# A change to a kernel

A Trainium2 kernel in raw Bass. Each change is traced through the code before it is run; then its result is given, and at the end why.

## The inputs

The reference program's inputs, by name, type and shape:

~~~text
x: float32 [2, 256, 512]
ctx_4096: float32 [2, 512, 512]
g_xattn: float32 [1]
g_ffn: float32 [1]
L0_xattn_x1_scale: float32 [1]
L0_xattn_x1_zp: float32 [1]
L0_xattn_x2_scale: float32 [1]
L0_xattn_x2_zp: float32 [1]
L0_ffn_w_gate: float32 [1376, 512]
L0_ffn_w_up: float32 [1376, 512]
L0_ffn_w_down: float32 [512, 1376]
~~~

## The kernel

This version passes the check below.

~~~python
from contextlib import ExitStack
import concourse.bass as bass
from concourse import mybir
F32 = mybir.dt.float32
BF16 = mybir.dt.bfloat16
F16 = mybir.dt.float16
I16 = mybir.dt.int16
ALU = mybir.AluOpType
ACT = mybir.ActivationFunctionType
AX_X = mybir.AxisListType.X
P = 128
F16_ZERO = 1536.0
ROUND = 1.5 * 2.0**23 + 0x6600
QMID = 128.0
LEVELS = 127.0
LN_EPS = 1e-5
CLIP = 1e-5
ROW1 = 32
def gated_layer(nc, x, ctx, w_gate_t, w_up_t, w_down_t, params, out):
    B, S, H = x.shape
    K = ctx.shape[1]
    I = w_gate_t.shape[1]
    T = B * S // P
    TB = S // P
    C = H // P
    KC = K // P
    NB = -(-I // P)
    LAST = I - (NB - 1) * P
    IP = NB * P
    G = 3
    GW = -(-I // G)
    R = 5
    LOT = 6
    group = [(j * GW, min(I, (j + 1) * GW)) for j in range(G)]
    W_COUNT = float(I * H)
    assert K == H and H == 512 and LAST % 32 == 0 and TB == 2
    WARM = [20, 0, 10, 5, 6, 6]
    down_part = [(0, 4), (4, 8), (8, NB)]
    with ExitStack() as stack:
        def sb(name, shape, dt):
            return stack.enter_context(nc.sbuf_tensor(name, shape, dt))
        def psum(name, shape, dt):
            return stack.enter_context(nc.psum_tensor(name, shape, dt))
        def sem(name):
            return stack.enter_context(nc.semaphore(name))
        prm = sb("prm", [P, 6], F32)
        gates = sb("gates", [P, 2], F32)
        inv_s = sb("inv_s", [P, 2], F32)
        mid_z = sb("mid_z", [P, 2], F32)
        neg_d = sb("neg_d", [P, 2], F32)
        k_dd = sb("k_dd", [P, 1], F32)
        c_attn = sb("c_attn", [P, 2], F32)
        xs = sb("xs", [P, T, H], F32)
        xq32 = sb("xq32", [P, T, H], F32)
        xq16 = sb("xq16", [P, T, H], BF16)
        ctx32 = sb("ctx32", [P, B, KC, H], F32)
        ctxq = sb("ctxq", [P, B, KC, H], BF16)
        p1t = sb("p1t", [P, C, T * P], BF16)
        x2t = sb("x2t", [P, C, T * P], BF16)
        rank_l = sb("rank_l", [ROW1 + 1, T * P], F32)
        rank_r = sb("rank_r", [ROW1 + 1, B, H], F32)
        wg32 = sb("wg32", [P, C, I], F32)
        wu32 = sb("wu32", [P, C, I], F32)
        wd32 = sb("wd32", [P, NB, H], F32)
        wgq = sb("wgq", [P, C, I], BF16)
        wuq = sb("wuq", [P, C, I], BF16)
        wdq = sb("wdq", [P, NB, H], BF16)
        relu_sq = sb("relu_sq", [P, T, I], F32)
        prod = sb("prod", [P, 2, IP], F32)
        prod_t = sb("prod_t", [P, 2, NB, P], BF16)
        junk_c = sb("junk_c", [P, 1], F32)
        eps_c = sb("eps_c", [P, 1], F32)
        round_c = sb("round_c", [P, 1], F32)
        id_bf = sb("id_bf", [P, P], BF16)
        id_f16 = sb("id_f16", [P, P], F16)
        ones_bf = sb("ones_bf", [P, ROW1 + 1], BF16)
        ones_32 = sb("ones_32", [P, P], F32)
        zeros = sb("zeros", [P, 512], BF16)
        stats = sb("stats", [P, 2, T, 6], F32)
        mv = sb("mv", [P, 2, T, 2], F32)
        ln = sb("ln", [P, 2, 8, T], F32)
        amax = sb("amax", [P, T], F32)
        isx = sb("isx", [P, T], F32)
        gated_f = sb("gated_f", [P, T], F32)
        gq = sb("gq", [P, 4, T], F32)
        c_out = sb("c_out", [P, T], F32)
        part = sb("part", [P, 3, C], F32)
        wmean = sb("wmean", [P, 3], F32)
        winv = sb("winv", [P, 3], F32)
        w_gu = sb("w_gu", [P, 2], F32)
        k_down = sb("k_down", [P, 1], F32)
        ring = [psum(f"ring{i}", [P, 512], F32) for i in range(R)]
        bank_t = [psum(f"bank_t{i}", [P, 1024], F16) for i in range(2)]
        bank_o = psum("bank_o", [P, 512], F32)
        row_bank = ring[T]
        def turned(t, dt):
            return bank_t[t % 2][:].bitcast(dt)[:, 0:C * P]
        prm_in = sem("prm_in")
        x_in = [sem(f"x_in{b}") for b in range(B)]
        ctx_in = [sem(f"ctx_in{i}") for i in range(2 * B)]
        w_in = [[sem(f"w{n}_in{i}") for i in range(C if n < 2 else len(down_part))] for n in range(3)]
        out_done = sem("out_done")
        consts_ready = sem("consts_ready")
        zeros_ready = sem("zeros_ready")
        pool_step = sem("pool_step")
        tanh_ready = sem("tanh_ready")
        prm_ready = sem("prm_ready")
        dve_step = sem("dve_step")
        var_ready = sem("var_ready")
        root_ready = sem("root_ready")
        norm1_ready = sem("norm1_ready")
        x_rounded = sem("x_rounded")
        x_rounded_act = sem("x_rounded_act")
        ctx_rounded_act = sem("ctx_rounded_act")
        ctx_rounded_pool = sem("ctx_rounded_pool")
        ctxq_ready = sem("ctxq_ready")
        xq_ready = sem("xq_ready")
        turned_ready = sem("turned_ready")
        p1t_ready = sem("p1t_ready")
        rows_ready = sem("rows_ready")
        rank_ready = sem("rank_ready")
        attn_ready = sem("attn_ready")
        x1_ready = sem("x1_ready")
        centred = sem("centred")
        x2_rounded = sem("x2_rounded")
        turned2_ready = sem("turned2_ready")
        x2t_ready = sem("x2t_ready")
        part_ready = sem("part_ready")
        total_ready = sem("total_ready")
        winv_ready = sem("winv_ready")
        w_rounded = [sem(f"w{n}_rounded") for n in range(3)]
        w_rounded_act = [sem(f"w{n}_rounded_act") for n in range(2)]
        wq_ready = [sem(f"w{n}q_ready") for n in range(3)]
        gate_ready = sem("gate_ready")
        relu_ready = sem("relu_ready")
        square_act = sem("square_act")
        square_dve = sem("square_dve")
        up_ready = sem("up_ready")
        prod_ready = sem("prod_ready")
        pscale_ready = sem("pscale_ready")
        prod_rounded = sem("prod_rounded")
        prod_turned = sem("prod_turned")
        prod_t_ready = sem("prod_t_ready")
        down_ready = sem("down_ready")
        out_ready = sem("out_ready")
        x_dram = x.rearrange("b (t p) h -> p b t h", p=P)
        out_dram = out.rearrange("b (t p) h -> p (b t) h", p=P)
        ctx_dram = ctx.rearrange("b (c p) n -> b p c n", p=P)
        gu_dram = [w.rearrange("(c p) i -> c p i", p=P) for w in (w_gate_t, w_up_t)]
        gu_32, gu_q = (wg32, wu32), (wgq, wuq)
        w_q16 = [w[:].bitcast(I16) for w in (wgq, wuq, wdq)]
        def piece(view, n, j):
            if n < 2:
                return view[:, :, group[j][0]:group[j][1]]
            return view[:, down_part[j][0]:down_part[j][1], :]
        def half_ctx(i):
            return i // 2, slice((i % 2) * KC // 2, (i % 2 + 1) * KC // 2)
        def blocks_of_lot(h):
            return (0, LOT) if h == 0 else (LOT, NB)
        round_on = [["dve", "act", "dve"], ["dve", "act", "dve"], ["pool", "pool", "pool"]]
        sum_on = [["act"] * 4, ["act", "act", "dve", "act"], ["act"] * 3]
        def rounded_before(n, j):
            return round_on[n][:j + 1].count(round_on[n][j])
        def round_weights(eng, n, j):
            return eng.tensor_scalar(piece(w_q16[n], n, j), piece((wg32, wu32, wd32)[n], n, j),
                                     winv[:, n:n + 1], 0.0, ALU.mult, ALU.add)
        def summed(n, i):
            if n < 2:
                return gu_32[n][:, i, :], gu_q[n][:, i, :]
            lo, hi = down_part[i]
            return wd32[:, lo:hi, :], wdq[:, lo:hi, :]
        def weights_landed(eng, n, i):
            eng.wait_ge(w_in[n][i], 32 if (n, i) == (2, len(down_part) - 1) else 16)
        block = stack.enter_context(nc.Block())
        @block.sync
        def _(sp):
            for b in range(B):
                sp.dma_start(xs[:, b * TB:(b + 1) * TB, :], x_dram[:, b]).then_inc(x_in[b], 16)
            for i in range(2 * B):
                b, rows = half_ctx(i)
                sp.dma_start(ctx32[:, b, rows, :], ctx_dram[b][:, rows, :]).then_inc(ctx_in[i], 16)
            for n in range(2):
                for c in range(C):
                    sp.dma_start(gu_32[n][:, c, :], gu_dram[n][c]).then_inc(w_in[n][c], 16)
            full = w_down_t[0:(NB - 1) * P].rearrange("(n p) h -> p n h", p=P)
            for i, (lo, hi) in enumerate(down_part):
                end = min(hi, NB - 1)
                sp.dma_start(wd32[:, lo:end, :], full[:, lo:end, :]).then_inc(w_in[2][i], 16)
            sp.dma_start(wd32[0:LAST, NB - 1, :], w_down_t[(NB - 1) * P:I, :]).then_inc(w_in[2][-1], 16)
            for t in range(T):
                sp.wait_ge(out_ready, t + 1)
                sp.dma_start(out_dram[:, t, :], xs[:, t, :]).then_inc(out_done, 16)
            sp.wait_ge(out_done, 16 * T)
        @block.gpsimd
        def _(pool):
            g = nc.gpsimd
            g.memset(eps_c[:], LN_EPS)
            g.memset(round_c[:], ROUND)
            g.memset(part[:], 0.0)
            g.memset(ones_bf[:], 1.0)
            g.memset(id_bf[:], 0.0)
            g.memset(id_f16[:], 0.0)
            g.memset(rank_l[:], 0.0)
            g.memset(rank_r[:], 0.0)
            g.memset(ones_32[:], 1.0).then_inc(pool_step, 1)
            pool.wait_ge(pool_step, 1)
            for eye in (id_bf, id_f16):
                last = g.affine_select(out=eye[:], in_=eye[:], compare_op=ALU.not_equal, fill=1.0, base=0,
                                       pattern=[[-1, P]], channel_multiplier=1)
            last.then_inc(pool_step, 1)
            pool.wait_ge(pool_step, 2)
            g.memset(rank_l[0:1, :], 1.0).then_inc(pool_step, 1)
            pool.wait_ge(pool_step, 3)
            g.memset(rank_r[ROW1:ROW1 + 1], 1.0).then_inc(pool_step, 1)
            pool.wait_ge(pool_step, 4)
            g.memset(wd32[LAST:P, NB - 1, :], 0.0).then_inc(pool_step, 1)
            pool.wait_ge(pool_step, 5)
            for i in range(2):
                last = g.memset(prod[:, i, I:IP], ROUND)
            last.then_inc(consts_ready, 1)
            pool.wait_ge(prm_ready, 1)
            for i in (1, 3):
                b, rows = half_ctx(i)
                pool.wait_ge(ctx_in[i], 16)
                g.tensor_scalar(ctxq[:, b, rows, :].bitcast(I16), ctx32[:, b, rows, :], inv_s[:, 1:2],
                                neg_d[:, 1:2], ALU.mult, ALU.add).then_inc(ctx_rounded_pool, 1)
            for j in range(len(down_part)):
                if j == 0:
                    pool.wait_ge(winv_ready, 3)
                round_weights(g, 2, j).then_inc(w_rounded[2], 1)
        @block.scalar
        def _(act):
            s = nc.scalar
            act.dma_start(prm[:], params.partition_broadcast(P)).then_inc(prm_in, 16)
            act.wait_ge(prm_in, 16)
            s.activation(gates[:], prm[:, 0:2], ACT.Tanh).then_inc(tanh_ready, 1)
            act.wait_ge(consts_ready, 1)
            s.activation(junk_c[:], eps_c[:], ACT.Sqrt)
            def sum_weights(n, i):
                weights_landed(act, n, i)
                src, dst = summed(n, i)
                s.activation(dst, src, ACT.Abs, accum_out=part[:, n, i:i + 1]).then_inc(part_ready, 1)
            def round_ctx(i):
                b, rows = half_ctx(i)
                act.wait_ge(ctx_in[i], 16)
                s.activation(ctxq[:, b, rows, :].bitcast(I16), ctx32[:, b, rows, :], ACT.Identity,
                             bias=neg_d[:, 1:2], scale=inv_s[:, 1:2]).then_inc(ctx_rounded_act, 1)
            def rank_rows(b):
                act.wait_ge(rows_ready, b + 1)
                r1 = slice(ROW1, ROW1 + 1)
                s.activation(rank_l[r1, b * S:(b + 1) * S], bank_o[r1, 0:S], ACT.Identity,
                             bias=k_dd[r1, :], scale=mid_z[r1, 1:2])
                s.activation(rank_r[0:1, b, :], row_bank[0:1, :], ACT.Identity,
                             scale=mid_z[0:1, 0:1]).then_inc(rank_ready, 1)
            def centre(b):
                act.wait_ge(var_ready, b + 2)
                sl = slice(b * TB, (b + 1) * TB)
                s.activation(ln[:, 1, 1, sl], ln[:, 1, 0, sl], ACT.Sqrt).then_inc(root_ready, 1)
                for t in range(b * TB, (b + 1) * TB):
                    s.activation(xq32[:, t, :], xs[:, t, :], ACT.Identity,
                                 bias=ln[:, 1, 2, t:t + 1]).then_inc(centred, 1)
            def gate_relu(t):
                for j, (lo, hi) in enumerate(group):
                    use = t * G + j
                    act.wait_ge(gate_ready, use + 1)
                    s.activation(relu_sq[:, t, lo:hi], ring[use % R][:, 0:hi - lo],
                                 ACT.Relu).then_inc(relu_ready, 1)
            def gate_square(t):
                act.wait_ge(relu_ready, (t + 1) * G)
                s.activation(relu_sq[:, t, :], relu_sq[:, t, :], ACT.Square).then_inc(square_act, 1)
            def round_gate_up(n, j):
                act.wait_ge(winv_ready, n + 1)
                s.activation(piece(w_q16[n], n, j), piece(gu_32[n], n, j), ACT.Copy,
                             scale=winv[:, n:n + 1]).then_inc(w_rounded_act[n], 1)
            def round_product(t):
                act.wait_ge(pscale_ready, t + 1)
                s.activation(prod[:, t % 2, 0:I], prod[:, t % 2, 0:I], ACT.Identity,
                             bias=round_c[:], scale=gq[:, 2, t:t + 1]).then_inc(prod_rounded, 1)
            def keep_product(t, h):
                act.wait_ge(prod_turned, 2 * t + h + 1)
                if h == 0 and t >= 2:
                    act.wait_ge(down_ready, t - 1)
                lo, hi = blocks_of_lot(h)
                s.activation(prod_t[:, t % 2, lo:hi, :],
                             bank_t[h][:, 0:(hi - lo) * P].rearrange("p (n q) -> p n q", q=P),
                             ACT.Copy, bias=-F16_ZERO).then_inc(prod_t_ready, 1)
            act.wait_ge(var_ready, 1)
            s.activation(ln[:, 0, 1, :], ln[:, 0, 0, :], ACT.Sqrt).then_inc(root_ready, 1)
            act.wait_ge(prm_ready, 1)
            round_ctx(0)
            act.wait_ge(norm1_ready, 1)
            for t in range(TB, T):
                s.activation(xq16[:, t, :].bitcast(I16), xs[:, t, :], ACT.Identity,
                             bias=ln[:, 0, 6, t:t + 1], scale=ln[:, 0, 5, t:t + 1]).then_inc(x_rounded_act, 1)
            round_ctx(2)
            sum_weights(0, 0)
            rank_rows(0)
            rank_rows(1)
            sum_weights(0, 1)
            centre(0)
            sum_weights(0, 2)
            centre(1)
            sum_weights(0, 3)
            round_gate_up(0, 1)
            sum_weights(1, 0)
            gate_relu(0)
            sum_weights(1, 1)
            gate_relu(1)
            sum_weights(1, 3)
            gate_relu(2)
            round_gate_up(1, 1)
            sum_weights(2, 0)
            gate_relu(3)
            gate_square(2)
            sum_weights(2, 1)
            gate_square(3)
            sum_weights(2, 2)
            for t in range(T):
                round_product(t)
                keep_product(t, 0)
                keep_product(t, 1)
        @block.vector
        def _(dve):
            v = nc.vector
            steps = [0]
            def mark(ins):
                steps[0] += 1
                ins.then_inc(dve_step, 1)
                return steps[0]
            def link(ins):
                dve.wait_ge(dve_step, mark(ins))
            def stats_of(m, t):
                return mark(v.bn_stats(stats[:, m, t, :], xs[:, t, :]))
            v.memset(zeros[:], 0.0).then_inc(zeros_ready, 1)
            dve.wait_ge(x_in[0], 16)
            for t in range(TB):
                stats_of(0, t)
            dve.wait_ge(prm_in, 16)
            v.reciprocal(inv_s[:], prm[:, 2:4])
            v.tensor_scalar(neg_d[:], prm[:, 4:6], -QMID, None, ALU.add)
            mids = mark(v.tensor_scalar(mid_z[:], prm[:, 4:6], -1.0, QMID, ALU.mult, ALU.add))
            s1s2 = mark(v.tensor_scalar(c_attn[:, 0:1], prm[:, 2:3], prm[:, 3:4], None, ALU.mult))
            dve.wait_ge(dve_step, mids)
            v.tensor_scalar(k_dd[:], mid_z[:, 0:1], mid_z[:, 1:2], float(K), ALU.mult, ALU.mult)
            dve.wait_ge(tanh_ready, 1)
            dve.wait_ge(dve_step, s1s2)
            v.tensor_tensor(c_attn[:, 1:2], c_attn[:, 0:1], gates[:, 0:1], ALU.mult).then_inc(prm_ready, 1)
            dve.wait_ge(x_in[1], 16)
            for t in range(TB, T):
                last = stats_of(0, t)
            dve.wait_ge(dve_step, last)
            for t in range(T):
                last = v.bn_aggr(mv[:, 0, t, :], stats[:, 0, t, :])
            link(last)
            def newton(m, sl, between=()):
                w = ln[:, m, :, sl]
                between = list(between)
                def step(ins):
                    n = mark(ins)
                    if between:
                        between.pop(0)()
                    dve.wait_ge(dve_step, n)
                step(v.reciprocal(w[:, 1], w[:, 1]))
                step(v.tensor_tensor(w[:, 3], w[:, 0], w[:, 1], ALU.mult))
                step(v.tensor_tensor(w[:, 3], w[:, 3], w[:, 1], ALU.mult))
                step(v.tensor_scalar(w[:, 3], w[:, 3], -0.5, 1.5, ALU.mult, ALU.add))
                step(v.tensor_tensor(w[:, 3], w[:, 3], w[:, 1], ALU.mult))
            every = slice(0, T)
            v.tensor_scalar(ln[:, 0, 0, :], mv[:, 0, :, 1], LN_EPS, None, ALU.add).then_inc(var_ready, 1)
            dve.wait_ge(root_ready, 1)
            newton(0, every)
            link(v.tensor_scalar(ln[:, 0, 5, :], ln[:, 0, 3, :], inv_s[:, 0:1], None, ALU.mult))
            link(v.tensor_tensor(ln[:, 0, 4, :], ln[:, 0, 5, :], mv[:, 0, :, 0], ALU.mult))
            v.tensor_scalar(ln[:, 0, 6, :], ln[:, 0, 4, :], -1.0, neg_d[:, 0:1], ALU.mult,
                            ALU.add).then_inc(norm1_ready, 1)
            dve.wait_ge(norm1_ready, 1)
            def round_x(t):
                v.tensor_scalar(xq16[:, t, :].bitcast(I16), xs[:, t, :], ln[:, 0, 5, t:t + 1],
                                ln[:, 0, 6, t:t + 1], ALU.mult, ALU.add).then_inc(x_rounded, 1)
            def clip_x(t):
                if t < TB:
                    dve.wait_ge(x_rounded, t + 1)
                else:
                    dve.wait_ge(x_rounded_act, t - TB + 1)
                v.tensor_scalar(xq16[:, t, :], xq16[:, t, :].bitcast(I16), -QMID, QMID - 1.0, ALU.max,
                                ALU.min).then_inc(xq_ready, 1)
            def clip_ctx(i):
                b, rows = half_ctx(i)
                dve.wait_ge((ctx_rounded_act, ctx_rounded_pool)[i % 2], i // 2 + 1)
                v.tensor_scalar(ctxq[:, b, rows, :], ctxq[:, b, rows, :].bitcast(I16), -QMID, QMID - 1.0,
                                ALU.max, ALU.min).then_inc(ctxq_ready, 1)
            def keep_p1t(t):
                dve.wait_ge(turned_ready, t + 1)
                v.tensor_copy(p1t[:, :, t * P:(t + 1) * P],
                              turned(t, BF16).rearrange("p (c q) -> p c q", q=P)).then_inc(p1t_ready, 1)
            def first_residual(t):
                dve.wait_ge(attn_ready, t + 1)
                v.scalar_tensor_tensor(out=xs[:, t, :], in0=ring[t][:], scalar=c_attn[:, 1:2],
                                       in1=xs[:, t, :], op0=ALU.mult, op1=ALU.add).then_inc(x1_ready, 1)
            def x1_stats(t):
                dve.wait_ge(x1_ready, t + 1)
                return stats_of(1, t)
            def x1_moments(b, stats_done):
                sl = slice(b * TB, (b + 1) * TB)
                dve.wait_ge(dve_step, stats_done)
                for t in range(b * TB, (b + 1) * TB):
                    last = v.bn_aggr(mv[:, 1, t, :], stats[:, 1, t, :])
                link(last)
                v.tensor_scalar(ln[:, 1, 2, sl], mv[:, 1, sl, 0], -1.0, None, ALU.mult)
                v.tensor_scalar(ln[:, 1, 0, sl], mv[:, 1, sl, 1], LN_EPS, None, ALU.add).then_inc(var_ready, 1)
            def x1_amax(t):
                dve.wait_ge(centred, t + 1)
                return mark(v.tensor_reduce(amax[:, t:t + 1], xq32[:, t, :], AX_X, ALU.max,
                                            apply_absolute_value=True))
            def x1_scales(b):
                sl = slice(b * TB, (b + 1) * TB)
                w = ln[:, 1, :, sl]
                link(v.tensor_tensor(w[:, 4], amax[:, sl], w[:, 3], ALU.mult))
                link(v.tensor_scalar(w[:, 4], w[:, 4], CLIP, None, ALU.max))
                link(v.reciprocal(w[:, 5], w[:, 4]))
                link(v.scalar_tensor_tensor(out=w[:, 6], in0=w[:, 5], scalar=LEVELS, in1=w[:, 3],
                                            op0=ALU.mult, op1=ALU.mult))
                v.tensor_scalar(isx[:, sl], w[:, 4], 1.0 / LEVELS, None, ALU.mult)
                for t in range(b * TB, (b + 1) * TB):
                    v.tensor_scalar(xq32[:, t, :], xq32[:, t, :], ln[:, 1, 6, t:t + 1], ROUND, ALU.mult,
                                    ALU.add).then_inc(x2_rounded, 1)
            def keep_x2t(t):
                dve.wait_ge(turned2_ready, t + 1)
                v.tensor_scalar(x2t[:, :, t * P:(t + 1) * P],
                                turned(t, F16).rearrange("p (c q) -> p c q", q=P), -F16_ZERO, None,
                                ALU.add).then_inc(x2t_ready, 1)
            def sum_weights(n, i):
                weights_landed(dve, n, i)
                v.tensor_reduce(part[:, n, i:i + 1], summed(n, i)[0],
                                AX_X, ALU.add, apply_absolute_value=True).then_inc(part_ready, 1)
            def weight_scale(n):
                dve.wait_ge(total_ready, n + 1)
                one = slice(n, n + 1)
                link(v.reduce_sum(wmean[:, one], bank_o[:, n * C:(n + 1) * C], AX_X))
                link(v.tensor_scalar(wmean[:, one], wmean[:, one], 1.0 / W_COUNT, CLIP, ALU.mult, ALU.max))
                v.reciprocal(winv[:, one], wmean[:, one]).then_inc(winv_ready, 1)
                dve.wait_ge(winv_ready, n + 1)
            def round_piece(n, j):
                round_weights(v, n, j).then_inc(w_rounded[n], 1)
            def clip_piece(n, j):
                dve.wait_ge(w_rounded_act[n] if round_on[n][j] == "act" else w_rounded[n], rounded_before(n, j))
                v.tensor_scalar(piece((wgq, wuq, wdq)[n], n, j), piece(w_q16[n], n, j), -1.0, 1.0, ALU.max,
                                ALU.min).then_inc(wq_ready[n], 1)
            def quantise_gate_up(n):
                round_piece(n, 0)
                clip_piece(n, 0)
                round_piece(n, 2)
                clip_piece(n, 1)
                clip_piece(n, 2)
            def gate_square(t):
                dve.wait_ge(relu_ready, (t + 1) * G)
                v.tensor_tensor(relu_sq[:, t, :], relu_sq[:, t, :], relu_sq[:, t, :],
                                ALU.mult).then_inc(square_dve, 1)
            for t in range(TB):
                round_x(t)
            for t in range(TB):
                clip_x(t)
            clip_ctx(0)
            for t in range(TB):
                keep_p1t(t)
            clip_ctx(1)
            for t in range(TB, T):
                clip_x(t)
            for t in range(TB, T):
                keep_p1t(t)
            clip_ctx(2)
            clip_ctx(3)
            for t in range(TB):
                first_residual(t)
            for t in range(TB):
                last = x1_stats(t)
            x1_moments(0, last)
            for t in range(TB, T):
                first_residual(t)
            dve.wait_ge(root_ready, 2)
            last = []
            newton(1, slice(0, TB), [lambda: last.append(x1_stats(2)), lambda: last.append(x1_stats(3)),
                                     lambda: x1_amax(0), lambda: last.append(x1_amax(1))])
            dve.wait_ge(dve_step, last[-1])
            x1_moments(1, last[1])
            x1_scales(0)
            for t in range(TB):
                keep_x2t(t)
            dve.wait_ge(root_ready, 3)
            newton(1, slice(TB, T), [lambda: x1_amax(2), lambda: last.append(x1_amax(3))])
            dve.wait_ge(dve_step, last[-1])
            x1_scales(1)
            for t in range(TB, T):
                keep_x2t(t)
            weight_scale(0)
            quantise_gate_up(0)
            sum_weights(1, 2)
            gate_square(0)
            weight_scale(1)
            quantise_gate_up(1)
            gate_square(1)
            link(v.tensor_scalar(w_gu[:, 0:1], wmean[:, 0:1], wmean[:, 0:1], wmean[:, 1:2], ALU.mult, ALU.mult))
            link(v.tensor_tensor(gated_f[:], isx[:], isx[:], ALU.mult))
            link(v.scalar_tensor_tensor(out=gated_f[:], in0=gated_f[:], scalar=w_gu[:, 0:1], in1=isx[:],
                                        op0=ALU.mult, op1=ALU.mult))
            def gated_product(t, j):
                lo, hi = group[j]
                use = t * G + j
                dve.wait_ge(up_ready, use + 1)
                if j == 0:
                    dve.wait_ge(square_dve if t < TB else square_act, t % TB + 1)
                    if t >= 2:
                        dve.wait_ge(prod_turned, 2 * (t - 1))
                v.tensor_tensor(prod[:, t % 2, lo:hi], ring[(T * G + use) % R][:, 0:hi - lo],
                                relu_sq[:, t, lo:hi], ALU.mult).then_inc(prod_ready, 1)
            def product_amax(t):
                dve.wait_ge(prod_ready, (t + 1) * G)
                return mark(v.tensor_reduce(gq[:, 0, t:t + 1], prod[:, t % 2, 0:I], AX_X, ALU.max,
                                            apply_absolute_value=True))
            def product_scale(t, between):
                one = slice(t, t + 1)
                n = mark(v.tensor_scalar(gq[:, 0, one], gq[:, 0, one], gated_f[:, one], CLIP, ALU.mult, ALU.max))
                between[0]()
                dve.wait_ge(dve_step, n)
                n = mark(v.reciprocal(gq[:, 1, one], gq[:, 0, one]))
                between[1]()
                dve.wait_ge(dve_step, n)
                v.tensor_scalar(gq[:, 2, one], gq[:, 1, one], gated_f[:, one], LEVELS, ALU.mult,
                                ALU.mult).then_inc(pscale_ready, 1)
            def down_factor(t):
                return mark(v.tensor_scalar(c_out[:, t:t + 1], gq[:, 0, t:t + 1], k_down[:, 0:1], None, ALU.mult))
            def second_residual(t):
                dve.wait_ge(down_ready, t + 1)
                v.scalar_tensor_tensor(out=xs[:, t, :], in0=bank_o[:], scalar=c_out[:, t:t + 1],
                                       in1=xs[:, t, :], op0=ALU.mult, op1=ALU.add).then_inc(out_ready, 1)
            def nothing():
                pass
            for j in range(G):
                gated_product(0, j)
            dve.wait_ge(dve_step, product_amax(0))
            product_scale(0, [lambda: gated_product(1, 0), lambda: gated_product(1, 1)])
            gated_product(1, 2)
            dve.wait_ge(dve_step, product_amax(1))
            product_scale(1, [lambda: gated_product(2, 0), lambda: gated_product(2, 1)])
            weight_scale(2)
            gated_product(2, 2)
            k_done = mark(v.tensor_scalar(k_down[:], wmean[:, 2:3], gates[:, 1:2], 1.0 / LEVELS, ALU.mult,
                                          ALU.mult))
            dve.wait_ge(dve_step, k_done)
            factor = [down_factor(0), down_factor(1)]
            clip_piece(2, 0)
            clip_piece(2, 1)
            dve.wait_ge(dve_step, product_amax(2))
            product_scale(2, [lambda: clip_piece(2, 2), nothing])
            factor.append(down_factor(2))
            for j in range(G):
                gated_product(3, j)
            dve.wait_ge(dve_step, factor[-1])
            second_residual(0)
            dve.wait_ge(dve_step, product_amax(3))
            product_scale(3, [nothing, nothing])
            second_residual(1)
            dve.wait_ge(dve_step, down_factor(3))
            second_residual(2)
            second_residual(3)
        @block.tensor
        def _(pe):
            m = nc.tensor
            def turn_x(t):
                pe.wait_ge(xq_ready, t + 1)
                if t >= 2:
                    pe.wait_ge(p1t_ready, t - 1)
                o = turned(t, BF16)
                for c in range(C):
                    last = m.transpose(o[:, c * P:(c + 1) * P], xq16[:, t, c * P:(c + 1) * P], id_bf[:])
                last.then_inc(turned_ready, 1)
            def turn_x1(t):
                pe.wait_ge(x2_rounded, t + 1)
                if t >= 2:
                    pe.wait_ge(x2t_ready, t - 1)
                o = turned(t, F16)
                low = xq32[:, t, :].bitcast(F16).rearrange("p (h two) -> p h two", two=2)
                for c in range(C):
                    last = m.transpose(o[:, c * P:(c + 1) * P], low[:, c * P:(c + 1) * P, 0], id_f16[:])
                last.then_inc(turned2_ready, 1)
            def row_sums(b):
                for c in range(C):
                    m.matmul(bank_o[0:ROW1 + 1, 0:S], ones_bf[:], p1t[:, c, b * S:(b + 1) * S],
                             start=(c == 0), stop=(c == C - 1))
                for c in range(KC):
                    last = m.matmul(row_bank[0:ROW1 + 1, :], ones_bf[:], ctxq[:, b, c, :],
                                    start=(c == 0), stop=(c == KC - 1))
                last.then_inc(rows_ready, 1)
            def attend(t):
                b = t // TB
                tok = slice(t * P, (t + 1) * P)
                pe.wait_ge(p1t_ready, t + 1)
                for c in range(KC):
                    if t % TB == 0 and c % 2 == 0:
                        pe.wait_ge(ctxq_ready, 2 * b + c // 2 + 1)
                    m.matmul(ring[t][:], p1t[:, c, tok], ctxq[:, b, c, :], start=(c == 0), stop=False)
            def attend_rank(t):
                pe.wait_ge(rank_ready, t // TB + 1)
                m.matmul(ring[t][:], rank_l[:, t * P:(t + 1) * P], rank_r[:, t // TB, :], start=False,
                         stop=True).then_inc(attn_ready, 1)
            def weight_total(n):
                pe.wait_ge(part_ready, (C, 2 * C, 2 * C + len(down_part))[n])
                m.matmul(bank_o[:, n * C:(n + 1) * C], ones_32[:], part[:, n, :], start=True,
                         stop=True).then_inc(total_ready, 1)
            def project(n, t):
                if n == 0:
                    pe.wait_ge(x2t_ready, t + 1)
                for j, (lo, hi) in enumerate(group):
                    use = (n * T + t) * G + j
                    if use < R:
                        pe.wait_ge(x1_ready, min(use + 1, T))
                    elif use - R < T * G:
                        pe.wait_ge(relu_ready, use - R + 1)
                    else:
                        pe.wait_ge(prod_ready, use - R - T * G + 1)
                    if t == 0:
                        pe.wait_ge(wq_ready[n], j + 1)
                    for c in range(C):
                        last = m.matmul(ring[use % R][:, 0:hi - lo], x2t[:, c, t * P:(t + 1) * P],
                                        gu_q[n][:, c, lo:hi], start=(c == 0), stop=(c == C - 1))
                    last.then_inc((gate_ready, up_ready)[n], 1)
            def turn_product(t):
                pe.wait_ge(prod_rounded, t + 1)
                low = prod[:, t % 2, :].bitcast(F16).rearrange("p (i two) -> p i two", two=2)
                for h in range(2):
                    if t >= 1:
                        pe.wait_ge(prod_t_ready, 2 * (t - 1) + h + 1)
                    lo, hi = blocks_of_lot(h)
                    for i in range(lo, hi):
                        last = m.transpose(bank_t[h][:, (i - lo) * P:(i - lo + 1) * P],
                                           low[:, i * P:(i + 1) * P, 0], id_f16[:])
                    last.then_inc(prod_turned, 1)
            def down(t):
                if t >= 1:
                    pe.wait_ge(out_ready, t)
                for i in range(NB):
                    if t == 0 and i in [lo for lo, _ in down_part]:
                        pe.wait_ge(wq_ready[2], [lo for lo, _ in down_part].index(i) + 1)
                    if i in (0, LOT):
                        pe.wait_ge(prod_t_ready, 2 * t + 1 + (i == LOT))
                    last = m.matmul(bank_o[:], prod_t[:, t % 2, i, :], wdq[:, i, :], start=(i == 0),
                                    stop=(i == NB - 1))
                last.then_inc(down_ready, 1)
            def keep_warm(bank, n):
                for _ in range(n):
                    m.matmul(bank[:], zeros[:, 0:P], zeros[:], start=True, stop=True)
            pe.wait_ge(zeros_ready, 1)
            keep_warm(ring[0], WARM[0])
            pe.wait_ge(consts_ready, 1)
            for t in range(TB):
                turn_x(t)
            keep_warm(ring[0], WARM[1])
            for t in range(TB, T):
                turn_x(t)
            for b in range(B):
                for t in range(b * TB, (b + 1) * TB):
                    attend(t)
                row_sums(b)
                for t in range(b * TB, (b + 1) * TB):
                    attend_rank(t)
            keep_warm(row_bank, WARM[2])
            for t in range(TB):
                turn_x1(t)
            keep_warm(row_bank, WARM[3])
            for t in range(TB, T):
                turn_x1(t)
            pe.wait_ge(x2t_ready, T)
            weight_total(0)
            keep_warm(row_bank, WARM[4])
            for t in range(T):
                project(0, t)
            weight_total(1)
            keep_warm(bank_t[0][:].bitcast(F32), WARM[5])
            project(1, 0)
            project(1, 1)
            weight_total(2)
            project(1, 2)
            turn_product(0)
            project(1, 3)
            down(0)
            for t in range(1, T):
                turn_product(t)
                down(t)
def kernel(x, ctx_4096, g_xattn, g_ffn, L0_xattn_x1_scale, L0_xattn_x1_zp, L0_xattn_x2_scale,
           L0_xattn_x2_zp, L0_ffn_w_gate, L0_ffn_w_up, L0_ffn_w_down):
    import numpy as np
    import concourse.bacc as bacc
    from concourse.bass_utils import run_bass_kernel_spmd
    scalars = [g_xattn, g_ffn, L0_xattn_x1_scale, L0_xattn_x2_scale, L0_xattn_x1_zp, L0_xattn_x2_zp]
    arrays = {
        "x": np.ascontiguousarray(x),
        "ctx": np.ascontiguousarray(ctx_4096),
        "w_gate_t": np.ascontiguousarray(np.asarray(L0_ffn_w_gate).T),
        "w_up_t": np.ascontiguousarray(np.asarray(L0_ffn_w_up).T),
        "w_down_t": np.ascontiguousarray(np.asarray(L0_ffn_w_down).T),
        "params": np.concatenate([np.asarray(a).reshape(1) for a in scalars]),
    }
    nc = bacc.Bacc("TRN2", target_bir_lowering=False, num_devices=1)
    args = [nc.dram_tensor(name, a.shape, mybir.dt.from_np(a.dtype), kind="ExternalInput").ap()
            for name, a in arrays.items()]
    out = nc.dram_tensor("out", arrays["x"].shape, F32, kind="ExternalOutput").ap()
    gated_layer(nc, *args, out)
    return run_bass_kernel_spmd(nc, [arrays], core_ids=[0]).results[0]["out"]
~~~

## The check

Each version is built for the chip and then run in the instruction-level simulator with its race detector on. The run must end, and the outputs must be finite and agree with the reference within bounds. A version can fail by a data race, a semaphore race, a deadlock, NaN or inf, wrong values, a read of memory that it has not written, or a refusal by the build. The simulator fills memory that was never written with NaN and refuses most reads of bytes that still belong to an earlier tile.

## Change 1, to the kernel above

~~~diff
--- before.py
+++ after.py
@@ -15,7 +15,6 @@
 LEVELS = 127.0
 LN_EPS = 1e-5
 CLIP = 1e-5
-ROW1 = 32
 def gated_layer(nc, x, ctx, w_gate_t, w_up_t, w_down_t, params, out):
     B, S, H = x.shape
     K = ctx.shape[1]
@@ -34,7 +33,7 @@
     group = [(j * GW, min(I, (j + 1) * GW)) for j in range(G)]
     W_COUNT = float(I * H)
     assert K == H and H == 512 and LAST % 32 == 0 and TB == 2
-    WARM = [20, 0, 10, 5, 6, 6]
+    WARM = [34, 4, 8, 5, 6, 4]
     down_part = [(0, 4), (4, 8), (8, NB)]
     with ExitStack() as stack:
         def sb(name, shape, dt):
@@ -48,8 +47,10 @@
         inv_s = sb("inv_s", [P, 2], F32)
         mid_z = sb("mid_z", [P, 2], F32)
         neg_d = sb("neg_d", [P, 2], F32)
-        k_dd = sb("k_dd", [P, 1], F32)
         c_attn = sb("c_attn", [P, 2], F32)
+        c_mid = sb("c_mid", [P, 2], F32)
+        c_kdd = sb("c_kdd", [P, 1], F32)
+        tok_rest = sb("tok_rest", [P, T], F32)
         xs = sb("xs", [P, T, H], F32)
         xq32 = sb("xq32", [P, T, H], F32)
         xq16 = sb("xq16", [P, T, H], BF16)
@@ -57,8 +58,6 @@
         ctxq = sb("ctxq", [P, B, KC, H], BF16)
         p1t = sb("p1t", [P, C, T * P], BF16)
         x2t = sb("x2t", [P, C, T * P], BF16)
-        rank_l = sb("rank_l", [ROW1 + 1, T * P], F32)
-        rank_r = sb("rank_r", [ROW1 + 1, B, H], F32)
         wg32 = sb("wg32", [P, C, I], F32)
         wu32 = sb("wu32", [P, C, I], F32)
         wd32 = sb("wd32", [P, NB, H], F32)
@@ -73,7 +72,7 @@
         round_c = sb("round_c", [P, 1], F32)
         id_bf = sb("id_bf", [P, P], BF16)
         id_f16 = sb("id_f16", [P, P], F16)
-        ones_bf = sb("ones_bf", [P, ROW1 + 1], BF16)
+        ones_bf = sb("ones_bf", [P, P], BF16)
         ones_32 = sb("ones_32", [P, P], F32)
         zeros = sb("zeros", [P, 512], BF16)
         stats = sb("stats", [P, 2, T, 6], F32)
@@ -92,7 +91,7 @@
         ring = [psum(f"ring{i}", [P, 512], F32) for i in range(R)]
         bank_t = [psum(f"bank_t{i}", [P, 1024], F16) for i in range(2)]
         bank_o = psum("bank_o", [P, 512], F32)
-        row_bank = ring[T]
+        col_bank = [bank_o, ring[T]]
         def turned(t, dt):
             return bank_t[t % 2][:].bitcast(dt)[:, 0:C * P]
         prm_in = sem("prm_in")
@@ -117,8 +116,11 @@
         xq_ready = sem("xq_ready")
         turned_ready = sem("turned_ready")
         p1t_ready = sem("p1t_ready")
-        rows_ready = sem("rows_ready")
-        rank_ready = sem("rank_ready")
+        col_sums = sem("col_sums")
+        row_sums = sem("row_sums")
+        tok_rest_ready = sem("tok_rest_ready")
+        rest_ready = sem("rest_ready")
+        x_rest_ready = sem("x_rest_ready")
         attn_ready = sem("attn_ready")
         x1_ready = sem("x1_ready")
         centred = sem("centred")
@@ -200,8 +202,6 @@
             g.memset(ones_bf[:], 1.0)
             g.memset(id_bf[:], 0.0)
             g.memset(id_f16[:], 0.0)
-            g.memset(rank_l[:], 0.0)
-            g.memset(rank_r[:], 0.0)
             g.memset(ones_32[:], 1.0).then_inc(pool_step, 1)
             pool.wait_ge(pool_step, 1)
             for eye in (id_bf, id_f16):
@@ -209,12 +209,8 @@
                                        pattern=[[-1, P]], channel_multiplier=1)
             last.then_inc(pool_step, 1)
             pool.wait_ge(pool_step, 2)
-            g.memset(rank_l[0:1, :], 1.0).then_inc(pool_step, 1)
+            g.memset(wd32[LAST:P, NB - 1, :], 0.0).then_inc(pool_step, 1)
             pool.wait_ge(pool_step, 3)
-            g.memset(rank_r[ROW1:ROW1 + 1], 1.0).then_inc(pool_step, 1)
-            pool.wait_ge(pool_step, 4)
-            g.memset(wd32[LAST:P, NB - 1, :], 0.0).then_inc(pool_step, 1)
-            pool.wait_ge(pool_step, 5)
             for i in range(2):
                 last = g.memset(prod[:, i, I:IP], ROUND)
             last.then_inc(consts_ready, 1)
@@ -224,6 +220,9 @@
                 pool.wait_ge(ctx_in[i], 16)
                 g.tensor_scalar(ctxq[:, b, rows, :].bitcast(I16), ctx32[:, b, rows, :], inv_s[:, 1:2],
                                 neg_d[:, 1:2], ALU.mult, ALU.add).then_inc(ctx_rounded_pool, 1)
+            for t in range(T):
+                pool.wait_ge(rest_ready, t + 1)
+                g.tensor_tensor(xs[:, t, :], xs[:, t, :], xq32[:, t, :], ALU.add).then_inc(x_rest_ready, 1)
             for j in range(len(down_part)):
                 if j == 0:
                     pool.wait_ge(winv_ready, 3)
@@ -245,13 +244,11 @@
                 act.wait_ge(ctx_in[i], 16)
                 s.activation(ctxq[:, b, rows, :].bitcast(I16), ctx32[:, b, rows, :], ACT.Identity,
                              bias=neg_d[:, 1:2], scale=inv_s[:, 1:2]).then_inc(ctx_rounded_act, 1)
-            def rank_rows(b):
-                act.wait_ge(rows_ready, b + 1)
-                r1 = slice(ROW1, ROW1 + 1)
-                s.activation(rank_l[r1, b * S:(b + 1) * S], bank_o[r1, 0:S], ACT.Identity,
-                             bias=k_dd[r1, :], scale=mid_z[r1, 1:2])
-                s.activation(rank_r[0:1, b, :], row_bank[0:1, :], ACT.Identity,
-                             scale=mid_z[0:1, 0:1]).then_inc(rank_ready, 1)
+            def zero_point_rest(t):
+                act.wait_ge(col_sums, t // TB + 1)
+                act.wait_ge(tok_rest_ready, 1)
+                s.activation(xq32[:, t, :], col_bank[t // TB][:], ACT.Identity, bias=tok_rest[:, t:t + 1],
+                             scale=c_mid[:, 0:1]).then_inc(rest_ready, 1)
             def centre(b):
                 act.wait_ge(var_ready, b + 2)
                 sl = slice(b * TB, (b + 1) * TB)
@@ -294,8 +291,8 @@
                              bias=ln[:, 0, 6, t:t + 1], scale=ln[:, 0, 5, t:t + 1]).then_inc(x_rounded_act, 1)
             round_ctx(2)
             sum_weights(0, 0)
-            rank_rows(0)
-            rank_rows(1)
+            for t in range(T):
+                zero_point_rest(t)
             sum_weights(0, 1)
             centre(0)
             sum_weights(0, 2)
@@ -341,13 +338,17 @@
             mids = mark(v.tensor_scalar(mid_z[:], prm[:, 4:6], -1.0, QMID, ALU.mult, ALU.add))
             s1s2 = mark(v.tensor_scalar(c_attn[:, 0:1], prm[:, 2:3], prm[:, 3:4], None, ALU.mult))
             dve.wait_ge(dve_step, mids)
-            v.tensor_scalar(k_dd[:], mid_z[:, 0:1], mid_z[:, 1:2], float(K), ALU.mult, ALU.mult)
+            v.tensor_scalar(c_kdd[:], mid_z[:, 0:1], mid_z[:, 1:2], float(K), ALU.mult,
+                            ALU.mult).then_inc(prm_ready, 1)
             dve.wait_ge(tanh_ready, 1)
             dve.wait_ge(dve_step, s1s2)
-            v.tensor_tensor(c_attn[:, 1:2], c_attn[:, 0:1], gates[:, 0:1], ALU.mult).then_inc(prm_ready, 1)
+            c_done = mark(v.tensor_tensor(c_attn[:, 1:2], c_attn[:, 0:1], gates[:, 0:1], ALU.mult))
             dve.wait_ge(x_in[1], 16)
             for t in range(TB, T):
                 last = stats_of(0, t)
+            dve.wait_ge(dve_step, c_done)
+            v.tensor_scalar(c_mid[:], mid_z[:], c_attn[:, 1:2], None, ALU.mult)
+            v.tensor_tensor(c_kdd[:], c_kdd[:], c_attn[:, 1:2], ALU.mult)
             dve.wait_ge(dve_step, last)
             for t in range(T):
                 last = v.bn_aggr(mv[:, 0, t, :], stats[:, 0, t, :])
@@ -395,6 +396,7 @@
                               turned(t, BF16).rearrange("p (c q) -> p c q", q=P)).then_inc(p1t_ready, 1)
             def first_residual(t):
                 dve.wait_ge(attn_ready, t + 1)
+                dve.wait_ge(x_rest_ready, t + 1)
                 v.scalar_tensor_tensor(out=xs[:, t, :], in0=ring[t][:], scalar=c_attn[:, 1:2],
                                        in1=xs[:, t, :], op0=ALU.mult, op1=ALU.add).then_inc(x1_ready, 1)
             def x1_stats(t):
@@ -470,6 +472,9 @@
                 keep_p1t(t)
             clip_ctx(2)
             clip_ctx(3)
+            dve.wait_ge(row_sums, 1)
+            v.tensor_scalar(tok_rest[:], bank_t[0][:].bitcast(F32)[:, 0:T], c_mid[:, 1:2], c_kdd[:], ALU.mult,
+                            ALU.add).then_inc(tok_rest_ready, 1)
             for t in range(TB):
                 first_residual(t)
             for t in range(TB):
@@ -542,23 +547,21 @@
             gated_product(1, 2)
             dve.wait_ge(dve_step, product_amax(1))
             product_scale(1, [lambda: gated_product(2, 0), lambda: gated_product(2, 1)])
+            gated_product(2, 2)
+            dve.wait_ge(dve_step, product_amax(2))
+            product_scale(2, [lambda: gated_product(3, 0), lambda: gated_product(3, 1)])
+            gated_product(3, 2)
             weight_scale(2)
-            gated_product(2, 2)
             k_done = mark(v.tensor_scalar(k_down[:], wmean[:, 2:3], gates[:, 1:2], 1.0 / LEVELS, ALU.mult,
                                           ALU.mult))
-            dve.wait_ge(dve_step, k_done)
-            factor = [down_factor(0), down_factor(1)]
             clip_piece(2, 0)
             clip_piece(2, 1)
-            dve.wait_ge(dve_step, product_amax(2))
-            product_scale(2, [lambda: clip_piece(2, 2), nothing])
-            factor.append(down_factor(2))
-            for j in range(G):
-                gated_product(3, j)
-            dve.wait_ge(dve_step, factor[-1])
-            second_residual(0)
+            clip_piece(2, 2)
+            dve.wait_ge(dve_step, k_done)
+            for t in range(T - 1):
+                last = down_factor(t)
             dve.wait_ge(dve_step, product_amax(3))
-            product_scale(3, [nothing, nothing])
+            product_scale(3, [lambda: second_residual(0), nothing])
             second_residual(1)
             dve.wait_ge(dve_step, down_factor(3))
             second_residual(2)
@@ -583,26 +586,26 @@
                 for c in range(C):
                     last = m.transpose(o[:, c * P:(c + 1) * P], low[:, c * P:(c + 1) * P, 0], id_f16[:])
                 last.then_inc(turned2_ready, 1)
-            def row_sums(b):
-                for c in range(C):
-                    m.matmul(bank_o[0:ROW1 + 1, 0:S], ones_bf[:], p1t[:, c, b * S:(b + 1) * S],
-                             start=(c == 0), stop=(c == C - 1))
+            def sum_columns(b):
                 for c in range(KC):
-                    last = m.matmul(row_bank[0:ROW1 + 1, :], ones_bf[:], ctxq[:, b, c, :],
-                                    start=(c == 0), stop=(c == KC - 1))
-                last.then_inc(rows_ready, 1)
+                    if c % 2 == 0:
+                        pe.wait_ge(ctxq_ready, 2 * b + c // 2 + 1)
+                    last = m.matmul(col_bank[b][:], ones_bf[:], ctxq[:, b, c, :], start=(c == 0),
+                                    stop=(c == KC - 1))
+                last.then_inc(col_sums, 1)
+            def sum_rows():
+                pe.wait_ge(p1t_ready, T)
+                for t in range(T):
+                    for c in range(C):
+                        last = m.matmul(bank_t[0][:].bitcast(F32)[:, t:t + 1], p1t[:, c, t * P:(t + 1) * P],
+                                        ones_bf[:, 0:1], start=(c == 0), stop=(c == C - 1))
+                last.then_inc(row_sums, 1)
             def attend(t):
-                b = t // TB
-                tok = slice(t * P, (t + 1) * P)
                 pe.wait_ge(p1t_ready, t + 1)
                 for c in range(KC):
-                    if t % TB == 0 and c % 2 == 0:
-                        pe.wait_ge(ctxq_ready, 2 * b + c // 2 + 1)
-                    m.matmul(ring[t][:], p1t[:, c, tok], ctxq[:, b, c, :], start=(c == 0), stop=False)
-            def attend_rank(t):
-                pe.wait_ge(rank_ready, t // TB + 1)
-                m.matmul(ring[t][:], rank_l[:, t * P:(t + 1) * P], rank_r[:, t // TB, :], start=False,
-                         stop=True).then_inc(attn_ready, 1)
+                    last = m.matmul(ring[t][:], p1t[:, c, t * P:(t + 1) * P], ctxq[:, t // TB, c, :],
+                                    start=(c == 0), stop=(c == KC - 1))
+                last.then_inc(attn_ready, 1)
             def weight_total(n):
                 pe.wait_ge(part_ready, (C, 2 * C, 2 * C + len(down_part))[n])
                 m.matmul(bank_o[:, n * C:(n + 1) * C], ones_32[:], part[:, n, :], start=True,
@@ -657,35 +660,38 @@
             keep_warm(ring[0], WARM[1])
             for t in range(TB, T):
                 turn_x(t)
-            for b in range(B):
-                for t in range(b * TB, (b + 1) * TB):
-                    attend(t)
-                row_sums(b)
-                for t in range(b * TB, (b + 1) * TB):
-                    attend_rank(t)
-            keep_warm(row_bank, WARM[2])
+            sum_columns(0)
+            attend(0)
+            sum_rows()
+            attend(1)
+            sum_columns(1)
+            attend(2)
+            attend(3)
+            pe.wait_ge(rest_ready, T)
+            keep_warm(ring[T], WARM[2])
             for t in range(TB):
                 turn_x1(t)
-            keep_warm(row_bank, WARM[3])
+            keep_warm(ring[T], WARM[3])
             for t in range(TB, T):
                 turn_x1(t)
             pe.wait_ge(x2t_ready, T)
             weight_total(0)
-            keep_warm(row_bank, WARM[4])
+            keep_warm(ring[T], WARM[4])
             for t in range(T):
                 project(0, t)
             weight_total(1)
             keep_warm(bank_t[0][:].bitcast(F32), WARM[5])
             project(1, 0)
             project(1, 1)
-            weight_total(2)
             project(1, 2)
             turn_product(0)
             project(1, 3)
-            down(0)
-            for t in range(1, T):
-                turn_product(t)
+            turn_product(1)
+            weight_total(2)
+            for t in range(T):
                 down(t)
+                if t + 2 < T:
+                    turn_product(t + 2)
 def kernel(x, ctx_4096, g_xattn, g_ffn, L0_xattn_x1_scale, L0_xattn_x1_zp, L0_xattn_x2_scale,
            L0_xattn_x2_zp, L0_ffn_w_gate, L0_ffn_w_up, L0_ffn_w_down):
     import numpy as np
~~~

### Trace

1. Hunks, in order.
 - `ROW1` is dropped and `WARM` becomes [34, 4, 8, 5, 6, 4].
 - `k_dd`, `rank_l` and `rank_r` go. `c_mid`, `c_kdd` and `tok_rest` arrive, and `ones_bf` widens to [128,128].
 - `row_bank` becomes `col_bank = [bank_o, ring[4]]`.
 - Semaphores `col_sums`, `row_sums`, `tok_rest_ready`, `rest_ready` and `x_rest_ready` replace two.
 - Pool loses the rank memsets and gains four in-place adds into `xs`.
 - ACT gets `zero_point_rest`, writing `xq32`.
 - DVE moves the `prm_ready` increment, computes the new constants and `tok_rest`, waits on `x_rest_ready`, and has a reordered tail.
 - PE gets `sum_columns`, `sum_rows`, a complete `attend` group, and a reordered tail.

2. Names. `row_bank`, `k_dd`, `ROW1`, `rank_ready` and `factor` have no remaining use. The PE function is now `sum_rows`, so `row_sums` inside it is still the semaphore. SBUF shrinks: 2048 + 4096 bytes leave and about 220 arrive.

3. Pool start. `pool_step` goes 1 (`ones_32`), 2 (`affine_select`), 3 (`wd32` tail), each waited at that value. `prod` padding then raises `consts_ready`. `ones_bf` is set before the instruction that raises `pool_step` to 1, and PE waits for `consts_ready` before using it.

4. `prm_ready`. Does the earlier increment still cover `inv_s` and `neg_d`? The `c_kdd` instruction follows `dve.wait_ge(dve_step, mids)`, and both writes precede `mids` on the strict FIFO of VectorE. They are covered. ACT and Pool no longer get `c_attn` from it, and ACT's first need of a related value is `c_mid`, behind `tok_rest_ready`.

5. Constants. `c_mid` reads `c_attn[:, 1:2]` after `wait_ge(dve_step, c_done)`. The in-place `c_kdd` reads its first value, written before `c_done` was issued. The Trainium skill warns that a same-engine read-after-write through a scalar operand is stale without a wait; `tok_rest` reads both constants only after the `link(last)` that follows `bn_aggr`, so the warning is met.

6. Algebra. Sum over K of (p1+m1)(p2+m2) is p1p2 + m1·colsum(p2) + m2·rowsum(p1) + K·m1·m2. The code gives colsum·`c_mid[0]`, rowsum·`c_mid[1]` and `c_kdd` = K·m1·m2·c, and the matmul part is multiplied by `c_attn[:, 1:2]` = c. With `ones_bf` [128,128] as stationary operand, every output partition has the column sum. `sum_rows` uses p1t as stationary and one column of ones, so partition p holds the sum of token p. The result matches the old rank term.

7. `sum_rows` in `bank_t[0]`. It writes fp32 columns 0..3 as four complete groups, one after another. Each start clears bits in the bank, but not data, and no earlier group adds again. `pe.wait_ge(p1t_ready, 4)` means `keep_p1t(0)` and `keep_p1t(2)` have read the bank. DVE reads after `row_sums` 1. The next PE write there is `turn_x1(0)`, behind `x2_rounded` 1, which DVE issues after `tok_rest`. No collision remains.

8. `bank_o` and `ring[4]`. `sum_columns(0)` fills `bank_o`, `col_sums`=1; `sum_columns(1)` fills `ring[4]`, `col_sums`=2. ACT reads `bank_o` for t=0,1 after 1, and `ring[4]` for t=2,3 after 2. Can PE overwrite either early? Next writers are `keep_warm(ring[T], 8)` and `weight_total(0)`; both come after `pe.wait_ge(rest_ready, T)`. Closed by that line.

9. `ctxq` waits moved out of `attend`. `sum_columns(0)` waits 1 and 2, preceding `attend(0)` and `attend(1)`; `sum_columns(1)` waits 3 and 4, preceding `attend(2)`. `clip_ctx` increments in that order. DVE reaches `keep_p1t(3)` without needing anything from PE beyond `turn_x`, so `sum_rows` is not in a cycle.

10. `xs` in place on Pool. Who still reads the old `xs`? DVE `bn_stats` and `round_x(0..1)` precede `tok_rest`; ACT rounding of t=2,3 precedes `zero_point_rest` on its own FIFO. Pool's `rest_ready` t+1 carries both. `first_residual(t)` waits `x_rest_ready` t+1, so its read and write follow Pool's add.

11. `xq32` reused as scratch. ACT writes row t, Pool reads it, and `centre` later overwrites it. `centre(0)` waits `var_ready` 2, raised after the statistics of `first_residual(0)` and `(1)`, which waited `x_rest_ready` 1 and 2. `centre(1)` waits 3, after residuals 2 and 3. Both overwrites are ordered.

12. Attention-stage cycle check. DVE `tok_rest` needs PE `sum_rows` only; ACT rest t=0 needs `tok_rest_ready` and `col_sums` 1; Pool has finished ctx pieces 1 and 3; then DVE residuals proceed. `sum_columns(1)` needs `ctxq_ready` 4, raised before `tok_rest`. It is acyclic.

13. Tail, PE side. `project(1,2)` uses 18..20 and waits `prod_ready` 2,3,4; 4 is `gated_product(1,0)`, placed inside `product_scale(0)`. `turn_product(0)` needs `pscale_ready` 1. `project(1,3)` waits 5,6,7; 7 is `gated_product(2,0)`, which waits `prod_turned` 2, already given. `turn_product(1)` needs `pscale_ready` 2 and `prod_t_ready` 1,2, from `keep_product(0,*)`.

14. Tail, DVE side. `gated_product(3,0)` waits `prod_turned` 4, given by `turn_product(1)`, which now precedes `down(0)`. `weight_scale(2)` needs `total_ready` 3, issued just after. Pool rounds after `winv_ready` 3, and clips raise `wq_ready[2]` to 3. `down(0)` overwrites `bank_o` only after its first wait there, so `reduce_sum` has read columns 8..11.

15. Does `second_residual(0)` inside `product_scale(3)` hang? It needs `down_ready` 1; `down(0)` needs `prod_t_ready` 2 and the clips, not `pscale_ready` 4. PE then runs `turn_product(2)` on `pscale_ready` 3 and `prod_t_ready` 3,4; `down(1)` waits `out_ready` 1. `turn_product(3)` gets `pscale_ready` 4 after residual 0. `keep_product(2,0)` waits `down_ready` 1, `keep_product(3,0)` waits 2, `down(3)` waits `out_ready` 3. All are reached.

16. Are `c_out[0..2]` safe? `down_factor(0..2)` come after `k_done` is waited, and `product_amax(3)`, marked later, is waited before residual 0. `down_factor(3)` is waited directly. `part_ready` 11 is still all eleven sums, and its lower thresholds keep their order through `winv_ready`.

17. Weighing. No hunk leaves an open access. The riskiest is Pool's in-place add to `xs` with `xq32` as scratch, closed by `dve.wait_ge(x_rest_ready, t + 1)`; next is the reuse of `bank_o`, closed by `pe.wait_ge(rest_ready, T)`. The forecast is a pass.

Verdict before the run: it passes the check (chance of passing: 90 in 100).

### Result

The version passed the check.

## Why change 1 passed

A near version deadlocked:

~~~text
DeadlockException: Deadlock detected!
simulate(): machine quiescent with 23 timeline(s) still parked — deadlock:
  core 0 I-114: parked on SemWait { wait: SyncWait { sync_type: semaphore, id: 149, ant_name: Some("winv_ready"), wait_mode: sem_ge_imm, wait_value: Some(3), wait_reg: None }, receive_overhead_ns: 35 }
  core 0 I-215: parked on SemWait { wait: SyncWait { sync_type: semaphore, id: 166, ant_name: Some("prod_turned"), wait_mode: sem_ge_imm, wait_value: Some(3), wait_reg: None }, receive_overhead_ns: 8 }
[cut]
~~~

From that version to this one:

~~~diff
--- before.py
+++ after.py
@@ -687,9 +687,10 @@
             turn_product(0)
             project(1, 3)
+            turn_product(1)
             weight_total(2)
-            down(0)
-            for t in range(1, T):
-                turn_product(t)
+            for t in range(T):
                 down(t)
+                if t + 2 < T:
+                    turn_product(t + 2)
 def kernel(x, ctx_4096, g_xattn, g_ffn, L0_xattn_x1_scale, L0_xattn_x1_zp, L0_xattn_x2_scale,
            L0_xattn_x2_zp, L0_ffn_w_gate, L0_ffn_w_up, L0_ffn_w_down):
~~~

The place most likely to break is the tail of the PE queue. DVE now issues `gated_product(3, 0)` inside `product_scale(2, ...)`, ahead of `weight_scale(2)` and the three `clip_piece(2, ...)` calls. For t=3 it waits `prod_turned` at 2 * (3 - 1) = 4, which only `turn_product(1)` supplies. In the passing version `turn_product(1)` stands before `weight_total(2)` and `down(0)`, and needs only `prod_rounded` 2 and `prod_t_ready` 1 and 2, all reachable.

The near version put `down(0)` before `turn_product(1)`. `down(0)` waits `wq_ready[2]` 1, raised by `clip_piece(2, 0)`, which is behind `gated_product(3, 0)` on DVE. DVE therefore waits for PE and PE for DVE. The two printed waits fit. `winv_ready` 3 is likely Pool's wait before rounding the down weights, starved because DVE never reaches `weight_scale(2)`. `prod_turned` 3 is likely ACT's `keep_product(1, 0)`, starved of `turn_product(1)`. The PE and DVE waits that form the cycle lie in the cut part; they are traced from code. The rule comes from the code: each queue's blocking waits hold everything behind them, so the order across queues must be acyclic.

On a chip. No chip run of this version is shown, and a pass in the simulator leaves that open.

The trace in hindsight. The forecast was right. Steps 13 and 14 decided it: they place `gated_product(3,0)` at `prod_turned` 4, "given by `turn_product(1)`, which now precedes `down(0)`", which is the exact difference from the near version. Step 15 then follows the rest of the tail to its end. Recounting gives the same values: `prod_ready` 2, 3, 4 and 5, 6, 7 for the last two projections, `prod_t_ready` 3 and 4 for `turn_product(2)`, and `part_ready` 11. The pass settles the doubts on `xs`, `xq32`, `bank_o` and `bank_t[0]` for the simulator. Step 17 ranked Pool's add and `bank_o` as riskiest and left out this queue order, although step 14 had closed it.

To carry over. When vector work that waits on a later transpose is moved ahead of the weight scaling and clipping that a matmul needs, check that the transpose stands before that matmul on the PE queue, counting the semaphore value at each wait.
